# A change to a kernel

A Trainium2 kernel in raw Bass. Each change is traced through the code before it is run; then its result is given, and at the end why.

## The inputs

From the reference program:

~~~python
kernel_name = 'mk_adaln_d1_jaxref_r8_50d014'
~~~

The reference program's inputs, by name, type and shape:

~~~text
L0_attn_X: float32 [1, 1024, 256]
L0_attn_W_in: float32 [768, 256]
L0_attn_b_in: float32 [768]
L0_attn_W_out: float32 [256, 256]
L0_attn_b_out: float32 [256]
L0_ffn_w1: float32 [704, 256]
L0_ffn_w2: float32 [704, 256]
L0_ffn_w3: float32 [256, 704]
L0_c: float32 [1, 256]
L0_wmod: float32 [256, 1536]
~~~

## The kernel

This version passes the check below.

~~~python
from contextlib import ExitStack
import numpy as np
import concourse.bass as bass
from concourse import mybir
F32 = mybir.dt.float32
F32R = mybir.dt.float32r
ALU = mybir.AluOpType
ACT = mybir.ActivationFunctionType
P = 128
S, D = 1024, 256
TILES = S // P
KC = D // P
ROT = D // 2
HALF = ROT // 2
HID = 704
FULL = HID // P
REST = HID - FULL * P
HC = FULL + 1
NH = 2
PAIRS = TILES // 2
N = S // NH
KEEP_WARM = 4
WARM_UP = 10
EPS = 1e-5
MIN_NORM = 1e-12
QUANT_EPS = 1e-8
MIN_GATE = 0.25
SA, CA, GA, SB, CB, GB = range(6)
def adaln_block(nc, x_in, w_in_t, b_in, b_q_cols, w_out_t, b_out_cols, w1_t, w2_t, w3_t, c_cols, wmod,
                cos_tok, sin_tok, cos_feat, sin_feat, ident_in, out):
    ctx = ExitStack()
    early = ExitStack()
    with ctx:
        def sb(name, shape, dt=F32):
            return ctx.enter_context(nc.sbuf_tensor(name, shape, dt))
        def early_sb(name, shape, dt=F32):
            return early.enter_context(nc.sbuf_tensor(name, shape, dt))
        def sem(name):
            return ctx.enter_context(nc.semaphore(name))
        x = sb("x", [P, TILES, D])
        w1 = sb("w1", [P, KC, HID])
        w2 = sb("w2", [P, KC, HID])
        w3 = sb("w3", [P, HC, D])
        c = sb("c", [P, KC])
        bq = sb("bq", [P, KC])
        bo = sb("bo", [P, KC])
        ident = sb("ident", [P, P])
        ones = sb("ones", [P, P])
        ones_r = sb("ones_r", [P, 2 * D], F32R)
        minus_half = sb("minus_half", [P, 2])
        sig_c = sb("sig_c", [P, KC])
        silu_c = sb("silu_c", [P, KC])
        mod = sb("mod", [P, 6, KC])
        scale1 = sb("scale1", [P, KC])
        scale2 = sb("scale2", [P, KC])
        gate_sign = sb("gate_sign", [P, 2, KC])
        gate_neg = sb("gate_neg", [P, 2, KC])
        gate_size = sb("gate_size", [P, 2, KC])
        rows_src = sb("rows_src", [P, 4, KC])
        shift = sb("shift", [P, KC])
        rows = sb("rows", [P, 4, D])
        stats = sb("stats", [P, 2, TILES, 6])
        meanvar = sb("meanvar", [P, 2, TILES, 2])
        var_eps = sb("var_eps", [P, 2, TILES])
        neg_mean = sb("neg_mean", [P, 2, TILES])
        rstd = sb("rstd", [P, 2, TILES])
        neg_mean_rstd = sb("neg_mean_rstd", [P, 2, TILES])
        xn = sb("xn", [P, TILES, D])
        x1 = sb("x1", [P, TILES, D])
        hm = sb("hm", [P, KC, S])
        hm_hi = sb("hm_hi", [P, KC, S], F32R)
        hm_lo = sb("hm_lo", [P, KC, S], F32R)
        abs_sum = sb("abs_sum", [P, 4])
        thr = sb("thr", [P, 3])
        nthr = sb("nthr", [P, 3])
        below_a, below_b = sb("below_a", [P, HC * D]), sb("below_b", [P, HC * D])
        w12q = sb("w12q", [P, KC, 2 * HID], F32R)
        w3q = sb("w3q", [P, HC, D], F32R)
        w_in = early_sb("w_in", [P, KC, 3 * D])
        w_hi = early_sb("w_hi", [P, KC, 3 * D], F32R)
        w_lo = early_sb("w_lo", [P, KC, 3 * D], F32R)
        w_out = early_sb("w_out", [P, KC, D])
        wm = early_sb("wm", [P, KC, 6 * D])
        cosk = early_sb("cosk", [P, TILES, HALF])
        sink = early_sb("sink", [P, TILES, 2, HALF])
        cosq = early_sb("cosq", [P, S])
        sinq = early_sb("sinq", [P, S])
        brow = early_sb("brow", [P, 2 * D])
        brow_r = early_sb("brow_r", [P, 2 * D], F32R)
        kv_in = early_sb("kv_in", [P, TILES, 2 * D])
        sq_junk = early_sb("sq_junk", [P, D])
        ssq = early_sb("ssq", [P, TILES])
        ssq_min = early_sb("ssq_min", [P, TILES])
        rnorm = early_sb("rnorm", [P, TILES])
        kc = early_sb("kc", [P, 4, 2, HALF])
        ks = early_sb("ks", [P, 4, 2, HALF])
        kr = early_sb("kr", [P, 4, 2, HALF])
        kv = early_sb("kv", [P, TILES, D])
        kv_sum = early_sb("kv_sum", [P, 2, D])
        a = early_sb("a", [P, KC])
        wa = early_sb("wa", [P, KC, D])
        qc = early_sb("qc", [P, 2, N])
        qs = early_sb("qs", [P, 2, N])
        q = early_sb("q", [P, KC, S])
        early.close()
        sig = sb("sig", [P, 3, N])
        hid = sb("hid", [P, 3, N])
        hid_hi = sb("hid_hi", [P, HC, S], F32R)
        hid_lo = sb("hid_lo", [P, FULL, S], F32R)
        bank = [ctx.enter_context(nc.psum_tensor(f"bank{i}", [P, 512], F32)) for i in range(8)]
        misc = bank[7]
        MOD0, G0, GB_ROW = 0, 32, D
        kv_bank = [bank[(4, 5, 0, 1)[t % 4]] for t in range(TILES)]
        q_bank = [(bank[2], bank[3]), (bank[4], bank[5])]
        y_bank = [bank[0], bank[1], bank[6], bank[2]]
        turn_bank = [[bank[i] for i in (0, 1, 2, 3)], [bank[i] for i in (3, 0, 1, 0)]]
        up_bank = [(bank[4], bank[5]), (bank[6], bank[7]), (bank[2], bank[3])]
        down_bank = [bank[i] for i in (0, 1, 4, 5, 6, 7, 2, 3)]
        x_loaded = [sem(f"x_loaded{i}") for i in range(3)]
        c_loaded, ident_loaded, bcol_loaded, brow_loaded = (
            sem("c_loaded"), sem("ident_loaded"), sem("bcol_loaded"), sem("brow_loaded"))
        wm_a_loaded, wm_ga_loaded, wm_b_loaded = sem("wm_a_loaded"), sem("wm_ga_loaded"), sem("wm_b_loaded")
        w_kv_loaded, w_q_loaded, w_out_loaded = sem("w_kv_loaded"), sem("w_q_loaded"), sem("w_out_loaded")
        ropek_loaded, ropeq_loaded = [sem("cosk_loaded"), sem("sink_loaded")], [sem("cosq_loaded"), sem("sinq_loaded")]
        ffn_loaded = [sem("w1_loaded"), sem("w2_loaded"), sem("w3_loaded")]
        out_stored = sem("out_stored")
        brow_zeroed, exponent_set, ones_set = sem("brow_zeroed"), sem("exponent_set"), sem("ones_set")
        sig_c_ready, silu_ready = sem("sig_c_ready"), sem("silu_ready")
        mod_summed, mod_a_ready, mod_ga_ready, mod_b_ready = (
            sem("mod_summed"), sem("mod_a_ready"), sem("mod_ga_ready"), sem("mod_b_ready"))
        gate_parts, gate_sized, gate_ready, shift_ready, rows_src_ready = (
            sem("gate_parts"), sem("gate_sized"), sem("gate_ready"), sem("shift_ready"), sem("rows_src_ready"))
        rows_spread, rows_ready = sem("rows_spread"), sem("rows_ready")
        stats_ready, aggr_ready, var_ready, rstd_ready, norm_ready = (
            sem("stats_ready"), sem("aggr_ready"), sem("var_ready"), sem("rstd_ready"), sem("norm_ready"))
        xn_ready, turned, hm_ready, hm_hi_ready, hm_lo_ready = (
            sem("xn_ready"), sem("turned"), sem("hm_ready"), sem("hm_hi_ready"), sem("hm_lo_ready"))
        w_hi_ready, w_lo_ready, brow_hi_ready, brow_lo_ready = (
            sem("w_hi_ready"), sem("w_lo_ready"), sem("brow_hi_ready"), sem("brow_lo_ready"))
        kv_done, kv_in_ready, squares_done = sem("kv_done"), sem("kv_in_ready"), sem("squares_done")
        rope_k_parts, rope_k_ready, kv_pass_ready, kv_rot_ready = (
            sem("rope_k_parts"), sem("rope_k_ready"), sem("kv_pass_ready"), sem("kv_rot_ready"))
        ssq_min_ready, rnorm_ready, kv_summed = sem("ssq_min_ready"), sem("rnorm_ready"), sem("kv_summed")
        a_summed, a_ready, wa_ready = sem("a_summed"), sem("a_ready"), sem("wa_ready")
        q_rot_done, q_pass_done, qc_ready, qs_ready, q_rot_ready, q_pass_ready = (
            sem("q_rot_done"), sem("q_pass_done"), sem("qc_ready"), sem("qs_ready"), sem("q_rot_ready"),
            sem("q_pass_ready"))
        res_scaled, res_added, res_ready, y_done, x1_ready = (
            sem("res_scaled"), sem("res_added"), sem("res_ready"), sem("y_done"), sem("x1_ready"))
        abs_done, gamma_summed, thr_ready, sign_ready = (
            sem("abs_done"), sem("gamma_summed"), sem("thr_ready"), sem("sign_ready"))
        w1_below_ready, w2_below_ready, w3_below_ready = (
            sem("w1_below_ready"), sem("w2_below_ready"), sem("w3_below_ready"))
        quant_ready = sem("quant_ready")
        up_done, sig_ready, hid_ready, hid_hi_ready, hid_lo_ready = (
            sem("up_done"), sem("sig_ready"), sem("hid_ready"), sem("hid_hi_ready"), sem("hid_lo_ready"))
        down_done, ffn_scaled, out_ready = sem("down_done"), sem("ffn_scaled"), sem("out_ready")
        ORDER = [(h, j) for h in range(NH) for j in range(HC)]
        def cols(h):
            return slice(h * N, (h + 1) * N)
        def pair_cols(i):
            return slice(2 * i * P, 2 * (i + 1) * P)
        def below(i):
            buf, (_, k, n) = (below_a, below_b, below_a)[i], (w1, w2, w3)[i].shape
            return buf[:, 0:k * n].rearrange("p (k n) -> p k n", n=n)
        def unit_rows(j):
            return slice(0, P if j < FULL else REST)
        block = ctx.enter_context(nc.Block())
        @block.sync
        def _(sp):
            xv = x_in.rearrange("(p t) d -> p t d", t=TILES)
            wv = w_in_t.rearrange("(k p) n -> p k n", p=P)
            wmv = wmod.rearrange("(k p) n -> p k n", p=P)
            sp.dma_start(x[:, 0:2, :], xv[:, 0:2, :]).then_inc(x_loaded[0], 16)
            sp.dma_start(wm[:, :, 0:GA * D], wmv[:, :, 0:GA * D]).then_inc(wm_a_loaded, 16)
            sp.dma_start(w_in[:, :, 0:2 * D], wv[:, :, 0:2 * D]).then_inc(w_kv_loaded, 16)
            sp.dma_start(x[:, 2:4, :], xv[:, 2:4, :]).then_inc(x_loaded[1], 16)
            sp.dma_start(x[:, 4:8, :], xv[:, 4:8, :]).then_inc(x_loaded[2], 16)
            sp.dma_start(wm[:, :, GA * D:SB * D], wmv[:, :, GA * D:SB * D]).then_inc(wm_ga_loaded, 16)
            sp.dma_start(w1[:, :, :], w1_t.rearrange("(k p) n -> p k n", p=P)).then_inc(ffn_loaded[0], 16)
            sp.dma_start(cosk[:, :, :], cos_tok.rearrange("(p t) d -> p t d", t=TILES)).then_inc(ropek_loaded[0], 16)
            sp.dma_start(sink[:, :, :, :], sin_tok.rearrange("(p t) (a d) -> p t a d", t=TILES, a=2)
                         ).then_inc(ropek_loaded[1], 16)
            sp.dma_start(w_in[:, :, 2 * D:], wv[:, :, 2 * D:]).then_inc(w_q_loaded, 16)
            sp.dma_start(w2[:, :, :], w2_t.rearrange("(k p) n -> p k n", p=P)).then_inc(ffn_loaded[1], 16)
            sp.dma_start(cosq[:, :], cos_feat).then_inc(ropeq_loaded[0], 16)
            sp.dma_start(sinq[:, :], sin_feat).then_inc(ropeq_loaded[1], 16)
            sp.dma_start(w_out[:, :, :], w_out_t.rearrange("(k p) n -> p k n", p=P)).then_inc(w_out_loaded, 16)
            sp.dma_start(wm[:, :, SB * D:], wmv[:, :, SB * D:]).then_inc(wm_b_loaded, 16)
            sp.dma_start(w3[:, 0:FULL, :], w3_t[0:FULL * P, :].rearrange("(k p) n -> p k n", p=P)
                         ).then_inc(ffn_loaded[2], 16)
            for r in (0, REST):
                sp.dma_start(w3[r:r + REST, FULL, :], w3_t[FULL * P:, :]).then_inc(ffn_loaded[2], 16)
            ov = out.rearrange("(p t) d -> p t d", t=TILES)
            stores = [(0, 2), (2, 4), (4, 6), (6, 7), (7, 8)]
            for t0, t1 in stores:
                sp.wait_ge(out_ready, t1)
                sp.dma_start(ov[:, t0:t1, :], x[:, t0:t1, :]).then_inc(out_stored, 16)
            sp.wait_ge(out_stored, 16 * len(stores))
        @block.scalar
        def _(act):
            act.dma_start(c[:, :], c_cols).then_inc(c_loaded, 16)
            act.dma_start(ident[:, :], ident_in).then_inc(ident_loaded, 16)
            nc.scalar.preload_act_table(ACT.Sigmoid)
            act.wait_ge(c_loaded, 16)
            nc.scalar.activation(sig_c[:, :], c[:, :], ACT.Sigmoid).then_inc(sig_c_ready, 1)
            act.wait_ge(brow_zeroed, 1)
            for r in (0, 32):
                act.dma_start(brow[r:r + 1, :], b_in[:, 0:2 * D]).then_inc(brow_loaded, 16)
            act.dma_start(bq[:, :], b_q_cols).then_inc(bcol_loaded, 16)
            act.dma_start(bo[:, :], b_out_cols).then_inc(bcol_loaded, 16)
            def modulate(layer, i):
                n = layer * PAIRS + i
                act.wait_ge(turned, n + 1)
                shift_c, scale_c = (SA, scale1) if layer == 0 else (SB, scale2)
                if layer == 1:
                    act.wait_ge(hm_lo_ready, PAIRS)
                for k in range(KC):
                    nc.scalar.activation(hm[:, k, pair_cols(i)], turn_bank[layer][i][:, k * 2 * P:(k + 1) * 2 * P],
                                         ACT.Identity, bias=mod[:, shift_c, k:k + 1], scale=scale_c[:, k:k + 1]
                                         ).then_inc(hm_ready, 1)
            def norm_apply(layer, i):
                src = (x, x1)[layer]
                act.wait_ge(norm_ready, layer * PAIRS + i + 1)
                if layer == 1:
                    act.wait_ge(res_scaled, i + 1)
                for t in (2 * i, 2 * i + 1):
                    nc.scalar.activation(xn[:, t, :], src[:, t, :], ACT.Identity, bias=neg_mean_rstd[:, layer, t:t + 1],
                                         scale=rstd[:, layer, t:t + 1]).then_inc(xn_ready, 1)
            act.wait_ge(mod_a_ready, 2)
            modulate(0, 0)
            modulate(0, 1)
            act.wait_ge(brow_loaded, 32)
            nc.scalar.activation(brow_r[:, :], brow[:, :], ACT.Identity).then_inc(brow_hi_ready, 1)
            def spread_rows(i, src, r):
                act.wait_ge(rows_spread, i)
                nc.scalar.activation(rows[:, r, :], src, ACT.Identity).then_inc(rows_ready, 1)
            def abs_sums(i):
                act.wait_ge(ffn_loaded[i], 48 if i == 2 else 16)
                if i < 2:
                    parts = [(slice(0, P), slice(0, KC))]
                else:
                    act.wait_ge(w_lo_ready, 2)
                    parts = [(slice(0, P), slice(0, FULL)), (slice(0, REST), slice(FULL, HC))]
                for m, (rows_, chunks) in enumerate(parts):
                    magnitudes = below(i) if i < 2 else w_in[:, :, :].rearrange("p k (h n) -> p (k h) n", n=D)
                    nc.scalar.activation(magnitudes[rows_, chunks, :], (w1, w2, w3)[i][rows_, chunks, :], ACT.Abs,
                                         accum_out=abs_sum[rows_, i + m:i + m + 1]).then_inc(abs_done, 1)
            abs_sums(0)
            norm_apply(0, 2)
            norm_apply(0, 3)
            for t in range(TILES):
                act.wait_ge(kv_done, t + 1)
                nc.scalar.activation(kv_in[:, t, :], kv_bank[t][:, :], ACT.Identity).then_inc(kv_in_ready, 1)
                act.wait_ge(kv_in_ready, t + 1)
                if t > 0:
                    act.wait_ge(squares_done, t)
                nc.scalar.activation(sq_junk[:, :], kv_in[:, t, 0:D], ACT.Square,
                                     accum_out=ssq[:, t:t + 1]).then_inc(squares_done, 1)
                if t in (2, 3):
                    modulate(0, t)
                if t == 3:
                    for r in range(2):
                        spread_rows(1, bank[6][:, r * D:(r + 1) * D], r)
                if t == 6:
                    spread_rows(2, bank[3][:, 0:D], 2)
                if t == 3:
                    abs_sums(1)
            def q_pass(h):
                act.wait_ge(q_pass_done, h + 1)
                act.wait_ge(bcol_loaded, 32)
                nc.scalar.activation(q[:, 1, cols(h)], q_bank[h][1][:, :], ACT.Identity, bias=bq[:, 1:2]
                                     ).then_inc(q_pass_ready, 1)
            act.wait_ge(thr_ready, 4)
            act.wait_ge(abs_done, 2)
            nc.scalar.activation(below(1), w2[:, :, :], ACT.Sign, bias=nthr[:, 1:2], scale=-1.0).then_inc(sign_ready, 1)
            q_pass(0)
            act.wait_ge(sign_ready, 1)
            nc.scalar.activation(below(1), below(1), ACT.Relu).then_inc(w2_below_ready, 1)
            q_pass(1)
            abs_sums(2)
            norm_apply(1, 0)
            act.wait_ge(mod_b_ready, 2)
            modulate(1, 0)
            norm_apply(1, 1)
            modulate(1, 1)
            spread_rows(3, misc[:, GB_ROW:GB_ROW + D], 3)
            norm_apply(1, 2)
            norm_apply(1, 3)
            def hid_hi_part(n):
                h, j = ORDER[n]
                r = unit_rows(j)
                act.wait_ge(hid_ready, n + 1)
                nc.scalar.activation(hid_hi[r, j, cols(h)], hid[r, n % 3, :], ACT.Identity).then_inc(hid_hi_ready, 1)
            for n, (h, j) in enumerate(ORDER):
                r = unit_rows(j)
                act.wait_ge(up_done, n + 1)
                if n >= 3:
                    act.wait_ge(hid_ready, n - 2)
                nc.scalar.activation(sig[r, n % 3, :], up_bank[n % 3][0][r, :], ACT.Sigmoid).then_inc(sig_ready, 1)
                if n >= 1:
                    hid_hi_part(n - 1)
                if n in (2, 3):
                    modulate(1, n)
            hid_hi_part(len(ORDER) - 1)
        @block.vector
        def _(dve):
            nc.vector.memset(brow[:, :], 0.0).then_inc(brow_zeroed, 1)
            def norm_stats(layer, i):
                src = (x, x1)[layer]
                n = layer * TILES + 2 * i
                for t in (2 * i, 2 * i + 1):
                    nc.vector.bn_stats(stats[:, layer, t, :], src[:, t, :]).then_inc(stats_ready, 1)
                for m, t in enumerate((2 * i, 2 * i + 1)):
                    dve.wait_ge(stats_ready, n + m + 1)
                    nc.vector.bn_aggr(meanvar[:, layer, t, :], stats[:, layer, t, :]).then_inc(aggr_ready, 1)
                dve.wait_ge(aggr_ready, n + 2)
                nc.vector.tensor_scalar(var_eps[:, layer, 2 * i:2 * i + 2], meanvar[:, layer, 2 * i:2 * i + 2, 1],
                                        EPS, None, ALU.add).then_inc(var_ready, 1)
                nc.vector.tensor_scalar(neg_mean[:, layer, 2 * i:2 * i + 2], meanvar[:, layer, 2 * i:2 * i + 2, 0],
                                        -1.0, None, ALU.mult).then_inc(var_ready, 1)
            def norm_apply(i):
                dve.wait_ge(rstd_ready, i + 1)
                for t in (2 * i, 2 * i + 1):
                    nc.vector.tensor_scalar(xn[:, t, :], x[:, t, :], meanvar[:, 0, t, 0:1],
                                            rstd[:, 0, t:t + 1], ALU.subtract, ALU.mult).then_inc(xn_ready, 1)
            def split_hm(layer, i):
                n = layer * PAIRS + i + 1
                cs = pair_cols(i)
                dve.wait_ge(hm_ready, KC * n)
                nc.vector.tensor_copy(hm_hi[:, :, cs], hm[:, :, cs]).then_inc(hm_hi_ready, 1)
                dve.wait_ge(hm_hi_ready, n)
                nc.vector.tensor_tensor(hm_lo[:, :, cs], hm[:, :, cs], hm_hi[:, :, cs].bitcast(F32), ALU.subtract
                                        ).then_inc(hm_lo_ready, 1)
            def w_hi_part(cs):
                nc.vector.tensor_copy(w_hi[:, :, cs], w_in[:, :, cs]).then_inc(w_hi_ready, 1)
            def gate(n, v, r):
                g, s = mod[:, v, :], n
                nc.vector.tensor_scalar(gate_sign[:, s, :], g, 0.0, 2.0, ALU.is_ge, ALU.mult).then_inc(gate_parts, 1)
                nc.vector.tensor_scalar(gate_neg[:, s, :], g, -1.0, MIN_GATE, ALU.mult, ALU.max
                                        ).then_inc(gate_parts, 1)
                dve.wait_ge(gate_parts, 2 * n + 2)
                nc.vector.tensor_tensor(gate_size[:, s, :], gate_neg[:, s, :], g, ALU.max).then_inc(gate_sized, 1)
                dve.wait_ge(gate_sized, n + 1)
                nc.vector.scalar_tensor_tensor(rows_src[:, r, :], gate_sign[:, s, :], -1.0, gate_size[:, s, :],
                                               ALU.add, ALU.mult).then_inc(gate_ready, 1)
            def threshold(i):
                dve.wait_ge(gamma_summed, i + 1)
                for dst, sign in ((thr, 1), (nthr, -1)):
                    nc.vector.tensor_scalar(dst[:, i:i + 1], misc[:, G0 + i:G0 + i + 1], sign * 0.5 / (HID * D),
                                            sign * 0.5 * QUANT_EPS, ALU.mult, ALU.add).then_inc(thr_ready, 1)
            def misc_cols(v0, v1):
                return misc[:, MOD0 + v0 * KC:MOD0 + v1 * KC]
            dve.wait_ge(x_loaded[0], 16)
            norm_stats(0, 0)
            dve.wait_ge(sig_c_ready, 1)
            nc.vector.tensor_tensor(silu_c[:, :], c[:, :], sig_c[:, :], ALU.mult).then_inc(silu_ready, 1)
            norm_apply(0)
            dve.wait_ge(x_loaded[1], 16)
            norm_stats(0, 1)
            norm_apply(1)
            dve.wait_ge(mod_summed, 1)
            nc.vector.tensor_scalar(scale1[:, :], misc_cols(CA, GA), 1.0, None, ALU.add).then_inc(mod_a_ready, 1)
            nc.vector.tensor_copy(mod[:, SA, :], misc_cols(SA, CA)).then_inc(mod_a_ready, 1)
            dve.wait_ge(w_kv_loaded, 16)
            w_hi_part(slice(0, 2 * D))
            split_hm(0, 0)
            split_hm(0, 1)
            dve.wait_ge(x_loaded[2], 16)
            norm_stats(0, 2)
            norm_stats(0, 3)
            threshold(0)
            dve.wait_ge(mod_summed, 2)
            nc.vector.tensor_copy(mod[:, GA, :], misc_cols(GA, SB)).then_inc(mod_ga_ready, 1)
            dve.wait_ge(bcol_loaded, 32)
            dve.wait_ge(mod_a_ready, 2)
            nc.vector.tensor_tensor(shift[:, :], mod[:, SA, :], bo[:, :], ALU.add).then_inc(shift_ready, 1)
            dve.wait_ge(mod_ga_ready, 1)
            gate(0, GA, 2)
            dve.wait_ge(gate_ready, 1)
            dve.wait_ge(shift_ready, 1)
            nc.vector.tensor_tensor(rows_src[:, 0, :], rows_src[:, 2, :], scale1[:, :], ALU.mult
                                    ).then_inc(rows_src_ready, 1)
            nc.vector.tensor_tensor(rows_src[:, 1, :], rows_src[:, 2, :], shift[:, :], ALU.mult
                                    ).then_inc(rows_src_ready, 1)
            def quantise(i, k0, k1):
                w = (w1, w2, w3)[i]
                dst = w3q[:, k0:k1, :] if i == 2 else w12q[:, k0:k1, i * HID:(i + 1) * HID]
                dve.wait_ge(thr_ready, 2 * i + 2)
                dve.wait_ge((w1_below_ready, w2_below_ready, w3_below_ready)[i], 1)
                nc.vector.scalar_tensor_tensor(dst, w[:, k0:k1, :], thr[:, i:i + 1], below(i)[:, k0:k1, :],
                                               ALU.is_gt, ALU.subtract).then_inc(quant_ready, 1)
            def rope_k(i):
                ts, s = slice(2 * i, 2 * i + 2), slice(2 * i % 4, 2 * i % 4 + 2)
                dve.wait_ge(kv_in_ready, 2 * i + 2)
                if i == 0:
                    dve.wait_ge(ropek_loaded[0], 16)
                    dve.wait_ge(ropek_loaded[1], 16)
                if i >= 2:
                    dve.wait_ge(rope_k_ready, i - 1)
                kk = kv_in[:, ts, 0:ROT].rearrange("p t (a d) -> p t a d", a=2)
                nc.vector.tensor_tensor(kc[:, s, :, :], kk, cosk[:, ts, :].unsqueeze(2).to_broadcast([P, 2, 2, HALF]),
                                        ALU.mult).then_inc(rope_k_parts, 1)
                for e in range(2):
                    nc.vector.tensor_tensor(ks[:, s, e, :], kk[:, :, 1 - e, :], sink[:, ts, e, :], ALU.mult
                                            ).then_inc(rope_k_parts, 1)
                nc.vector.tensor_tensor(kv[:, ts, ROT:], kv_in[:, ts, ROT:D], kv_in[:, ts, D + ROT:], ALU.mult
                                        ).then_inc(kv_pass_ready, 1)
            def norm_guard(i):
                dve.wait_ge(squares_done, 2 * i + 2)
                nc.vector.tensor_scalar(ssq_min[:, 2 * i:2 * i + 2], ssq[:, 2 * i:2 * i + 2], MIN_NORM * MIN_NORM,
                                        None, ALU.max).then_inc(ssq_min_ready, 1)
            def times_v(i):
                s = slice(2 * i % 4, 2 * i % 4 + 2)
                dve.wait_ge(rope_k_ready, i + 1)
                nc.vector.tensor_tensor(kv[:, 2 * i:2 * i + 2, 0:ROT],
                                        kr[:, s, :, :].rearrange("p t a d -> p t (a d)"),
                                        kv_in[:, 2 * i:2 * i + 2, D:D + ROT], ALU.mult).then_inc(kv_rot_ready, 1)
            def sum_kv(i):
                dve.wait_ge(kv_rot_ready, i + 1)
                dve.wait_ge(kv_pass_ready, i + 1)
                dve.wait_ge(rnorm_ready, i + 1)
                for e in range(2):
                    t = 2 * i + e
                    if i == 0:
                        nc.vector.tensor_scalar(kv_sum[:, e, :], kv[:, t, :], rnorm[:, t:t + 1], None, ALU.mult
                                                ).then_inc(kv_summed, 1)
                    else:
                        dve.wait_ge(kv_summed, t - 1)
                        nc.vector.scalar_tensor_tensor(kv_sum[:, e, :], kv[:, t, :], rnorm[:, t:t + 1],
                                                       kv_sum[:, e, :], ALU.mult, ALU.add).then_inc(kv_summed, 1)
            rope_k(0)
            norm_guard(0)
            dve.wait_ge(w_q_loaded, 16)
            w_hi_part(slice(2 * D, 3 * D))
            split_hm(0, 2)
            times_v(0)
            sum_kv(0)
            quantise(0, 0, 1)
            rope_k(1)
            norm_guard(1)
            split_hm(0, 3)
            times_v(1)
            sum_kv(1)
            quantise(0, 1, 2)
            rope_k(2)
            norm_guard(2)
            times_v(2)
            rope_k(3)
            norm_guard(3)
            threshold(1)
            sum_kv(2)
            def q_cos(h):
                dve.wait_ge(q_rot_done, h + 1)
                nc.vector.scalar_tensor_tensor(qc[:, h, :], q_bank[h][0][:, :], bq[:, 0:1], cosq[:, cols(h)],
                                               ALU.add, ALU.mult).then_inc(qc_ready, 1)
            def q_sin(h):
                for a0, b0 in ((HALF, 0), (0, HALF)):
                    nc.vector.scalar_tensor_tensor(qs[b0:b0 + HALF, h, :], q_bank[h][0][a0:a0 + HALF, :],
                                                   bq[a0:a0 + HALF, 0:1], sinq[a0:a0 + HALF, cols(h)],
                                                   ALU.add, ALU.mult).then_inc(qs_ready, 1)
            for r in ropeq_loaded:
                dve.wait_ge(r, 16)
            q_cos(0)
            times_v(3)
            sum_kv(3)
            q_sin(0)
            dve.wait_ge(a_summed, 1)
            nc.vector.tensor_copy(a[:, :], bank[6][:, 0:KC]).then_inc(a_ready, 1)
            dve.wait_ge(a_ready, 1)
            dve.wait_ge(w_out_loaded, 16)
            dve.wait_ge(rows_ready, 3)
            for k in range(KC):
                nc.vector.scalar_tensor_tensor(wa[:, k, :], w_out[:, k, :], a[:, k:k + 1], rows[:, 2, :],
                                               ALU.mult, ALU.mult).then_inc(wa_ready, 1)
            dve.wait_ge(mod_summed, 3)
            nc.vector.tensor_copy(mod[:, SB:, :].rearrange("p v k -> p (v k)"), misc_cols(SB, 6)
                                  ).then_inc(mod_b_ready, 1)
            nc.vector.tensor_scalar(scale2[:, :], misc_cols(CB, GB), 1.0, None, ALU.add).then_inc(mod_b_ready, 1)
            q_cos(1)
            def add_y(i):
                dve.wait_ge(y_done, i + 1)
                dve.wait_ge(res_ready, i + 1)
                pair = x1[:, 2 * i:2 * i + 2, :].rearrange("p t d -> p (t d)")
                nc.vector.tensor_tensor(pair, y_bank[i][:, :], pair, ALU.add).then_inc(x1_ready, 1)
                dve.wait_ge(x1_ready, i + 1)
            add_y(0)
            norm_stats(1, 0)
            q_sin(1)
            add_y(1)
            norm_stats(1, 1)
            quantise(1, 0, 1)
            dve.wait_ge(mod_b_ready, 1)
            gate(1, GB, 3)
            threshold(2)
            split_hm(1, 0)
            quantise(1, 1, 2)
            split_hm(1, 1)
            for i in (2, 3):
                add_y(i)
                norm_stats(1, i)
            def product(n):
                h, j = ORDER[n]
                first, second = up_bank[n % 3]
                r = unit_rows(j)
                dve.wait_ge(sig_ready, n + 1)
                if n >= 3:
                    dve.wait_ge(hid_lo_ready, n - 2)
                    dve.wait_ge(hid_hi_ready, n - 2)
                src = second[:, :] if j < FULL else first[REST:P, :]
                nc.vector.tensor_tensor(hid[r, n % 3, :], src, sig[r, n % 3, :], ALU.mult).then_inc(hid_ready, 1)
            def hid_lo_part(n):
                h, j = ORDER[n]
                r = unit_rows(j)
                dve.wait_ge(hid_hi_ready, n + 1)
                lo = hid_lo[:, j, cols(h)] if j < FULL else hid_hi[REST:P, FULL, cols(h)]
                nc.vector.tensor_tensor(lo, hid[r, n % 3, :], hid_hi[r, j, cols(h)].bitcast(F32),
                                        ALU.subtract).then_inc(hid_lo_ready, 1)
            for n in range(len(ORDER)):
                product(n)
                if n >= 1:
                    hid_lo_part(n - 1)
                if n in (2, 3):
                    split_hm(1, n)
                if n == 6:
                    quantise(2, 0, HC)
            hid_lo_part(len(ORDER) - 1)
            dve.wait_ge(rows_ready, 4)
            for t in range(TILES):
                dve.wait_ge(down_done, t + 1)
                nc.vector.tensor_tensor(x[:, t, :], down_bank[t][:, 0:D], rows[:, 3, :], ALU.mult
                                        ).then_inc(ffn_scaled, 1)
                dve.wait_ge(ffn_scaled, t + 1)
                nc.vector.tensor_tensor(x[:, t, :], x[:, t, :], x1[:, t, :], ALU.add).then_inc(out_ready, 1)
        @block.gpsimd
        def _(pool):
            nc.gpsimd.memset(minus_half[:, :], -0.5).then_inc(exponent_set, 1)
            nc.gpsimd.memset(ones[:, :], 1.0).then_inc(ones_set, 1)
            nc.gpsimd.memset(ones_r[:, :].bitcast(F32), 1.0).then_inc(ones_set, 1)
            def inv_std(layer, i):
                pool.wait_ge(var_ready, 2 * (layer * PAIRS + i + 1))
                pair = slice(2 * i, 2 * i + 2)
                nc.gpsimd.tensor_tensor(rstd[:, layer, pair], var_eps[:, layer, pair], minus_half[:, :], ALU.pow
                                        ).then_inc(rstd_ready, 1)
                pool.wait_ge(rstd_ready, layer * PAIRS + i + 1)
                nc.gpsimd.tensor_tensor(neg_mean_rstd[:, layer, pair], neg_mean[:, layer, pair], rstd[:, layer, pair],
                                        ALU.mult).then_inc(norm_ready, 1)
            pool.wait_ge(exponent_set, 1)
            inv_std(0, 0)
            inv_std(0, 1)
            def w_lo_part(n, cs):
                pool.wait_ge(w_hi_ready, n)
                nc.gpsimd.tensor_tensor(w_lo[:, :, cs], w_in[:, :, cs], w_hi[:, :, cs].bitcast(F32), ALU.subtract
                                        ).then_inc(w_lo_ready, 1)
            w_lo_part(1, slice(0, 2 * D))
            pool.wait_ge(brow_hi_ready, 1)
            pool.wait_ge(w_lo_ready, 1)
            nc.gpsimd.tensor_tensor(brow_r[32:33, :], brow[32:33, :], brow_r[32:33, :].bitcast(F32), ALU.subtract
                                    ).then_inc(brow_lo_ready, 1)
            pool.wait_ge(brow_lo_ready, 1)
            inv_std(0, 2)
            inv_std(0, 3)
            def residual(i, *steps):
                ts = slice(2 * i, 2 * i + 2)
                def row(r):
                    return rows[:, r, :].unsqueeze(1).to_broadcast([P, 2, D])
                if 0 in steps:
                    if i == 0:
                        pool.wait_ge(rows_ready, 2)
                    pool.wait_ge(xn_ready, 2 * i + 2)
                    nc.gpsimd.tensor_tensor(x1[:, ts, :], xn[:, ts, :], row(0), ALU.mult).then_inc(res_scaled, 1)
                if 1 in steps:
                    pool.wait_ge(res_scaled, i + 1)
                    nc.gpsimd.tensor_tensor(x1[:, ts, :], x1[:, ts, :], x[:, ts, :], ALU.add).then_inc(res_added, 1)
                if 2 in steps:
                    pool.wait_ge(res_added, i + 1)
                    nc.gpsimd.tensor_tensor(x1[:, ts, :], x1[:, ts, :], row(1), ALU.add).then_inc(res_ready, 1)
            def rope_k_sum(i):
                s = slice(2 * i % 4, 2 * i % 4 + 2)
                pool.wait_ge(rope_k_parts, 3 * (i + 1))
                if i >= 2:
                    pool.wait_ge(kv_rot_ready, i - 1)
                nc.gpsimd.tensor_tensor(kr[:, s, :, :], kc[:, s, :, :], ks[:, s, :, :], ALU.add).then_inc(rope_k_ready, 1)
            def inv_norm(i):
                pool.wait_ge(ssq_min_ready, i + 1)
                nc.gpsimd.tensor_tensor(rnorm[:, 2 * i:2 * i + 2], ssq_min[:, 2 * i:2 * i + 2],
                                        minus_half[:, :], ALU.pow).then_inc(rnorm_ready, 1)
            def q_sum(h):
                pool.wait_ge(qc_ready, h + 1)
                pool.wait_ge(qs_ready, 2 * (h + 1))
                nc.gpsimd.tensor_tensor(q[:, 0, cols(h)], qc[:, h, :], qs[:, h, :], ALU.add).then_inc(q_rot_ready, 1)
            def flags_below(i):
                pool.wait_ge(thr_ready, 2 * i + 2)
                nc.gpsimd.tensor_scalar(below(i), (w1, w2, w3)[i][:, :, :], nthr[:, i:i + 1], None, ALU.is_lt
                                        ).then_inc((w1_below_ready, w2_below_ready, w3_below_ready)[i], 1)
            pool.wait_ge(abs_done, 1)
            flags_below(0)
            rope_k_sum(0)
            inv_norm(0)
            w_lo_part(2, slice(2 * D, 3 * D))
            residual(0, 0)
            rope_k_sum(1)
            inv_norm(1)
            residual(0, 1)
            rope_k_sum(2)
            inv_norm(2)
            residual(0, 2)
            rope_k_sum(3)
            inv_norm(3)
            residual(1, 0, 1)
            q_sum(0)
            residual(1, 2)
            q_sum(1)
            residual(2, 0, 1)
            inv_std(1, 0)
            residual(2, 2)
            inv_std(1, 1)
            residual(3, 0, 1, 2)
            inv_std(1, 2)
            inv_std(1, 3)
            pool.wait_ge(quant_ready, KC)
            flags_below(2)
        @block.tensor
        def _(pe):
            def mod_columns(v0, v1, signal=True):
                for m in range(v0 * KC, v1 * KC):
                    for k in range(KC):
                        last = nc.tensor.matmul(misc[:, MOD0 + m:MOD0 + m + 1], wm[:, k, m * P:(m + 1) * P],
                                                silu_c[:, k:k + 1], start=(k == 0), stop=(k == KC - 1))
                if signal:
                    last.then_inc(mod_summed, 1)
            def turn(layer, i, first=False):
                if first:
                    pe.wait_ge(ident_loaded, 16)
                pe.wait_ge(xn_ready, layer * TILES + 2 * i + 2)
                for k in range(KC):
                    for e in range(2):
                        at = (k * 2 + e) * P
                        last = nc.tensor.transpose(turn_bank[layer][i][:, at:at + P],
                                                   xn[:, 2 * i + e, k * P:(k + 1) * P], ident[:, :])
                last.then_inc(turned, 1)
            def kv_tiles(*tiles):
                def term(t, x_part, w_part, first=False):
                    for k in range(KC):
                        nc.tensor.matmul(kv_bank[t][:, :], x_part[:, k, t * P:(t + 1) * P], w_part[:, k, 0:2 * D],
                                         start=(first and k == 0), stop=False)
                for t in tiles:
                    if t in (2, 3):
                        pe.wait_ge(hm_ready, KC * (t - 1))
                    if t >= 4:
                        pe.wait_ge(kv_in_ready, t - 3)
                    pe.wait_ge(hm_hi_ready, t // 2 + 1)
                    pe.wait_ge(w_hi_ready, 1)
                    term(t, hm_hi, w_hi, first=True)
                for t in tiles:
                    pe.wait_ge(hm_lo_ready, t // 2 + 1)
                    term(t, hm_lo, w_hi)
                for t in tiles:
                    pe.wait_ge(w_lo_ready, 1)
                    term(t, hm_hi, w_lo)
                    pe.wait_ge(brow_lo_ready, 1)
                    nc.tensor.matmul(kv_bank[t][:, :], ones_r[:, 0:P], brow_r[:, :], start=False, stop=True
                                     ).then_inc(kv_done, 1)
            def spread(dst, r):
                for k in range(KC):
                    last = nc.tensor.transpose(dst[:, k * P:(k + 1) * P],
                                               rows_src[:, r, k:k + 1].to_broadcast([P, P]), ident[:, :])
                return last
            def gamma(i):
                pe.wait_ge(abs_done, i + 1)
                if i > 0:
                    pe.wait_ge(thr_ready, 2 * i)
                g = misc[:, G0 + i:G0 + i + 1]
                if i < 2:
                    nc.tensor.matmul(g, ones[:, :], abs_sum[:, i:i + 1], start=True, stop=True).then_inc(gamma_summed, 1)
                else:
                    pe.wait_ge(abs_done, 4)
                    nc.tensor.matmul(g, ones[:, :], abs_sum[:, 2:3], start=True, stop=False)
                    nc.tensor.matmul(g, ones[0:REST, :], abs_sum[0:REST, 3:4], start=False, stop=True
                                     ).then_inc(gamma_summed, 1)
            def keep_warm(n):
                pe.wait_ge(kv_in_ready, TILES)
                for _ in range(n):
                    nc.tensor.matmul(bank[1][:, :], ones_r[:, 0:P], ones_r[:, :], start=True, stop=True)
            pe.wait_ge(ones_set, 2)
            for _ in range(WARM_UP):
                nc.tensor.matmul(bank[6][:, :], ones_r[:, 0:P], ones_r[:, :], start=True, stop=True)
            pe.wait_ge(silu_ready, 1)
            pe.wait_ge(wm_a_loaded, 16)
            mod_columns(SA, GA)
            turn(0, 0, first=True)
            turn(0, 1)
            kv_tiles(0, 1)
            pe.wait_ge(wm_ga_loaded, 16)
            pe.wait_ge(mod_a_ready, 2)
            mod_columns(GA, SB)
            gamma(0)
            turn(0, 2)
            kv_tiles(2)
            turn(0, 3)
            pe.wait_ge(rows_src_ready, 2)
            spread(bank[6][:, 0:D], 0)
            spread(bank[6][:, D:2 * D], 1).then_inc(rows_spread, 1)
            kv_tiles(3)
            kv_tiles(4)
            kv_tiles(5)
            pe.wait_ge(hm_ready, KC * PAIRS)
            spread(bank[3][:, 0:D], 2).then_inc(rows_spread, 1)
            kv_tiles(6)
            kv_tiles(7)
            gamma(1)
            def q_part(h, m, done):
                cs = slice(2 * D + m * P, 2 * D + (m + 1) * P)
                terms = [(w_hi, hm_hi), (w_hi, hm_lo), (w_lo, hm_hi)]
                for i, (w, t) in enumerate(terms):
                    if i == 2:
                        pe.wait_ge(w_lo_ready, 2)
                    for k in range(KC):
                        last = nc.tensor.matmul(q_bank[h][m][:, :], w[:, k, cs], t[:, k, cols(h)],
                                                start=(i == 0 and k == 0), stop=(i == 2 and k == KC - 1))
                last.then_inc(done, 1)
            pe.wait_ge(w_hi_ready, 2)
            q_part(0, 0, q_rot_done)
            pe.wait_ge(rows_ready, 3)
            q_part(0, 1, q_pass_done)
            pe.wait_ge(kv_in_ready, 6)
            pe.wait_ge(wm_b_loaded, 16)
            pe.wait_ge(thr_ready, 4)
            mod_columns(SB, GB, False)
            q_part(1, 0, q_rot_done)
            mod_columns(GB, 6)
            q_part(1, 1, q_pass_done)
            pe.wait_ge(kv_summed, TILES)
            pe.wait_ge(rows_ready, 2)
            for m in range(KC):
                for e in range(2):
                    last = nc.tensor.matmul(bank[6][:, m:m + 1], kv_sum[:, e, m * P:(m + 1) * P], ones[:, 0:1],
                                            start=(e == 0), stop=(e == 1))
            last.then_inc(a_summed, 1)
            def y_pair(i):
                if i < 2:
                    pe.wait_ge(kv_in_ready, TILES)
                if i == 3:
                    pe.wait_ge(qs_ready, 2)
                pe.wait_ge(q_rot_ready, i // 2 + 1)
                pe.wait_ge(q_pass_ready, i // 2 + 1)
                for e in range(2):
                    for k in range(KC):
                        t = 2 * i + e
                        last = nc.tensor.matmul(y_bank[i][:, e * D:(e + 1) * D], q[:, k, t * P:(t + 1) * P],
                                                wa[:, k, :], start=(k == 0), stop=(k == KC - 1))
                last.then_inc(y_done, 1)
            keep_warm(KEEP_WARM)
            pe.wait_ge(wa_ready, KC)
            y_pair(0)
            y_pair(1)
            pe.wait_ge(mod_b_ready, 2)
            gamma(2)
            turn(1, 0)
            y_pair(2)
            pe.wait_ge(gate_ready, 2)
            pe.wait_ge(thr_ready, 6)
            spread(misc[:, GB_ROW:GB_ROW + D], 3).then_inc(rows_spread, 1)
            pe.wait_ge(x1_ready, 1)
            turn(1, 1)
            y_pair(3)
            def up(n):
                h, j = ORDER[n]
                if n >= 3:
                    pe.wait_ge(hid_ready, n - 2)
                if n == 1:
                    pe.wait_ge(rows_ready, 4)
                    pe.wait_ge(x1_ready, 3)
                if n == 2:
                    pe.wait_ge(x1_ready, 4)
                    pe.wait_ge(hm_ready, KC * (PAIRS + 1))
                c0 = (j * P, (FULL + 1 + j) * P)
                for m in range(2 if j < FULL else 1):
                    for i, t in enumerate((hm_hi, hm_lo)):
                        for k in range(KC):
                            last = nc.tensor.matmul(up_bank[n % 3][m][:, :], w12q[:, k, c0[m]:c0[m] + P],
                                                    t[:, k, cols(h)], start=(i == 0 and k == 0),
                                                    stop=(i == 1 and k == KC - 1))
                last.then_inc(up_done, 1)
            pe.wait_ge(quant_ready, 2 * KC)
            pe.wait_ge(hm_hi_ready, PAIRS + 2)
            pe.wait_ge(hm_lo_ready, PAIRS + 2)
            pe.wait_ge(qs_ready, 4)
            up(0)
            for n in range(1, len(ORDER)):
                if n == 2:
                    pe.wait_ge(x1_ready, 2)
                    turn(1, 2)
                if n == 3:
                    pe.wait_ge(hm_ready, KC * (PAIRS + 2))
                    turn(1, 3)
                if n == HC:
                    pe.wait_ge(hm_hi_ready, 2 * PAIRS)
                    pe.wait_ge(hm_lo_ready, 2 * PAIRS)
                up(n)
            pe.wait_ge(quant_ready, 2 * KC + 1)
            pe.wait_ge(hm_ready, KC * 2 * PAIRS)
            for t in range(TILES):
                if t == 2:
                    pe.wait_ge(hid_ready, len(ORDER) - 2)
                if t == 4:
                    pe.wait_ge(hid_ready, len(ORDER) - 1)
                if t == 6:
                    pe.wait_ge(hid_ready, len(ORDER))
                for j in range(HC):
                    n = HC * (t // (TILES // NH)) + j + 1
                    pe.wait_ge(hid_hi_ready, n)
                    if j == FULL:
                        pe.wait_ge(hid_lo_ready, n)
                    last = nc.tensor.matmul(down_bank[t][:, 0:D], hid_hi[:, j, t * P:(t + 1) * P], w3q[:, j, :],
                                            start=(j == 0), stop=(j == FULL))
                    if j < FULL:
                        pe.wait_ge(hid_lo_ready, n)
                        nc.tensor.matmul(down_bank[t][:, 0:D], hid_lo[:, j, t * P:(t + 1) * P], w3q[:, j, :],
                                         start=False, stop=False)
                last.then_inc(down_done, 1)
def rope_tables():
    inv_freq = (np.float32(1.0) / np.float32(10000.0) ** (np.arange(0, ROT, 2, dtype=np.float32) / np.float32(ROT)))
    freqs = np.arange(S, dtype=np.float32)[:, None] * inv_freq.astype(np.float32)[None, :]
    return np.cos(freqs).astype(np.float32), np.sin(freqs).astype(np.float32)
def kernel(**inputs):
    import concourse.bacc as bacc
    from concourse.bass_utils import run_bass_kernel_spmd
    g = {n: np.asarray(v) for n, v in inputs.items()}
    order = np.concatenate([np.arange(0, ROT, 2), np.arange(1, ROT, 2), np.arange(ROT, D)])
    rows_q, rows_k, rows_v = order, D + order, 2 * D + order
    kvq = np.concatenate([rows_k, rows_v, rows_q])
    cos, sin = rope_tables()
    token = np.arange(S).reshape(P, TILES).T.reshape(-1)
    hid2 = np.concatenate([np.arange(FULL * P, HID), np.arange(FULL * P)])
    arrays = {
        "x_in": g["L0_attn_X"][0],
        "w_in_t": g["L0_attn_W_in"][kvq].T,
        "b_in": g["L0_attn_b_in"][kvq][None, :],
        "b_q_cols": g["L0_attn_b_in"][rows_q].reshape(KC, P).T,
        "w_out_t": g["L0_attn_W_out"].T[order],
        "b_out_cols": g["L0_attn_b_out"].reshape(KC, P).T,
        "w1_t": g["L0_ffn_w1"].T,
        "w2_t": g["L0_ffn_w2"][hid2].T,
        "w3_t": g["L0_ffn_w3"].T,
        "c_cols": g["L0_c"].reshape(KC, P).T,
        "wmod": g["L0_wmod"],
        "cos_tok": cos,
        "sin_tok": np.concatenate([-sin, sin], axis=1),
        "cos_feat": np.concatenate([cos[token].T, cos[token].T], axis=0),
        "sin_feat": np.concatenate([sin[token].T, -sin[token].T], axis=0),
        "ident_in": np.eye(P, dtype=np.float32),
    }
    arrays = {n: np.ascontiguousarray(v) for n, v in arrays.items()}
    nc = bacc.Bacc("TRN2", target_bir_lowering=False, num_devices=1)
    args = [nc.dram_tensor(n, v.shape, mybir.dt.from_np(v.dtype), kind="ExternalInput").ap()
            for n, v in arrays.items()]
    out = nc.dram_tensor("out", (S, D), F32, kind="ExternalOutput").ap()
    adaln_block(nc, *args, out)
    r = run_bass_kernel_spmd(nc, [arrays], core_ids=[0])
    return np.asarray(r.results[0]["out"]).reshape(1, S, D)
~~~

## The check

Each version is built for the chip and then run in the instruction-level simulator with its race detector on. The run must end, and the outputs must be finite and agree with the reference within bounds. A version can fail by a data race, a semaphore race, a deadlock, NaN or inf, wrong values, a read of memory that it has not written, or a refusal by the build. The simulator fills memory that was never written with NaN and refuses most reads of bytes that still belong to an earlier tile. The race detector takes semaphore waits and drains, with what follows from them, as order. Queue order serves between TensorE's matmuls and transposes, except in the row-tile case below; on another engine it does not order a compute instruction's write after an earlier compute instruction's read, whatever the distance. It also counts as data races, when nothing orders them, two engines on one PSUM bank and 32-partition quadrant, reads included; two matmuls from different row tiles of one tiling mode into one bank and quadrant; and two Pool instructions in which different Q7 cores both read or both write the same 16 partitions, the cores being counted from each operand's start partition. A wait on an engine's compute instruction covers its earlier compute instructions. Most reads of SBUF or PSUM bytes last written under another tensor's name are refused, padding included.

## Change 1, to the kernel above

~~~diff
--- before.py
+++ after.py
@@ -20,7 +20,7 @@
 PAIRS = TILES // 2
 N = S // NH
 KEEP_WARM = 4
-WARM_UP = 10
+WARM_UP = 12
 EPS = 1e-5
 MIN_NORM = 1e-12
 QUANT_EPS = 1e-8
@@ -227,6 +227,8 @@
                 for t in (2 * i, 2 * i + 1):
                     nc.scalar.activation(xn[:, t, :], src[:, t, :], ACT.Identity, bias=neg_mean_rstd[:, layer, t:t + 1],
                                          scale=rstd[:, layer, t:t + 1]).then_inc(xn_ready, 1)
+            act.wait_ge(w_kv_loaded, 16)
+            nc.scalar.activation(w_hi[:, :, 0:2 * D], w_in[:, :, 0:2 * D], ACT.Identity).then_inc(w_hi_ready, 1)
             act.wait_ge(mod_a_ready, 2)
             modulate(0, 0)
             modulate(0, 1)
@@ -332,8 +334,6 @@
                 dve.wait_ge(hm_hi_ready, n)
                 nc.vector.tensor_tensor(hm_lo[:, :, cs], hm[:, :, cs], hm_hi[:, :, cs].bitcast(F32), ALU.subtract
                                         ).then_inc(hm_lo_ready, 1)
-            def w_hi_part(cs):
-                nc.vector.tensor_copy(w_hi[:, :, cs], w_in[:, :, cs]).then_inc(w_hi_ready, 1)
             def gate(n, v, r):
                 g, s = mod[:, v, :], n
                 nc.vector.tensor_scalar(gate_sign[:, s, :], g, 0.0, 2.0, ALU.is_ge, ALU.mult).then_inc(gate_parts, 1)
@@ -358,12 +358,10 @@
             norm_apply(0)
             dve.wait_ge(x_loaded[1], 16)
             norm_stats(0, 1)
-            norm_apply(1)
             dve.wait_ge(mod_summed, 1)
             nc.vector.tensor_scalar(scale1[:, :], misc_cols(CA, GA), 1.0, None, ALU.add).then_inc(mod_a_ready, 1)
             nc.vector.tensor_copy(mod[:, SA, :], misc_cols(SA, CA)).then_inc(mod_a_ready, 1)
-            dve.wait_ge(w_kv_loaded, 16)
-            w_hi_part(slice(0, 2 * D))
+            norm_apply(1)
             split_hm(0, 0)
             split_hm(0, 1)
             dve.wait_ge(x_loaded[2], 16)
@@ -432,7 +430,7 @@
             rope_k(0)
             norm_guard(0)
             dve.wait_ge(w_q_loaded, 16)
-            w_hi_part(slice(2 * D, 3 * D))
+            nc.vector.tensor_copy(w_hi[:, :, 2 * D:], w_in[:, :, 2 * D:]).then_inc(w_hi_ready, 1)
             split_hm(0, 2)
             times_v(0)
             sum_kv(0)
@@ -478,6 +476,7 @@
                                   ).then_inc(mod_b_ready, 1)
             nc.vector.tensor_scalar(scale2[:, :], misc_cols(CB, GB), 1.0, None, ALU.add).then_inc(mod_b_ready, 1)
             q_cos(1)
+            q_sin(1)
             def add_y(i):
                 dve.wait_ge(y_done, i + 1)
                 dve.wait_ge(res_ready, i + 1)
@@ -486,15 +485,14 @@
                 dve.wait_ge(x1_ready, i + 1)
             add_y(0)
             norm_stats(1, 0)
-            q_sin(1)
+            quantise(1, 0, 1)
             add_y(1)
             norm_stats(1, 1)
-            quantise(1, 0, 1)
             dve.wait_ge(mod_b_ready, 1)
             gate(1, GB, 3)
             threshold(2)
+            quantise(1, 1, 2)
             split_hm(1, 0)
-            quantise(1, 1, 2)
             split_hm(1, 1)
             for i in (2, 3):
                 add_y(i)
@@ -611,10 +609,11 @@
             q_sum(0)
             residual(1, 2)
             q_sum(1)
-            residual(2, 0, 1)
+            residual(2, 0)
             inv_std(1, 0)
+            residual(2, 1)
+            inv_std(1, 1)
             residual(2, 2)
-            inv_std(1, 1)
             residual(3, 0, 1, 2)
             inv_std(1, 2)
             inv_std(1, 3)
@@ -678,18 +677,17 @@
                     nc.tensor.matmul(g, ones[:, :], abs_sum[:, 2:3], start=True, stop=False)
                     nc.tensor.matmul(g, ones[0:REST, :], abs_sum[0:REST, 3:4], start=False, stop=True
                                      ).then_inc(gamma_summed, 1)
-            def keep_warm(n):
-                pe.wait_ge(kv_in_ready, TILES)
+            def keep_warm(dst, n):
                 for _ in range(n):
-                    nc.tensor.matmul(bank[1][:, :], ones_r[:, 0:P], ones_r[:, :], start=True, stop=True)
+                    nc.tensor.matmul(dst[:, :], ones_r[:, 0:P], ones_r[:, :], start=True, stop=True)
             pe.wait_ge(ones_set, 2)
-            for _ in range(WARM_UP):
-                nc.tensor.matmul(bank[6][:, :], ones_r[:, 0:P], ones_r[:, :], start=True, stop=True)
+            keep_warm(bank[6], WARM_UP)
+            turn(0, 0, first=True)
             pe.wait_ge(silu_ready, 1)
             pe.wait_ge(wm_a_loaded, 16)
             mod_columns(SA, GA)
-            turn(0, 0, first=True)
             turn(0, 1)
+            keep_warm(bank[6], KEEP_WARM)
             kv_tiles(0, 1)
             pe.wait_ge(wm_ga_loaded, 16)
             pe.wait_ge(mod_a_ready, 2)
@@ -728,8 +726,6 @@
             pe.wait_ge(thr_ready, 4)
             mod_columns(SB, GB, False)
             q_part(1, 0, q_rot_done)
-            mod_columns(GB, 6)
-            q_part(1, 1, q_pass_done)
             pe.wait_ge(kv_summed, TILES)
             pe.wait_ge(rows_ready, 2)
             for m in range(KC):
@@ -737,6 +733,8 @@
                     last = nc.tensor.matmul(bank[6][:, m:m + 1], kv_sum[:, e, m * P:(m + 1) * P], ones[:, 0:1],
                                             start=(e == 0), stop=(e == 1))
             last.then_inc(a_summed, 1)
+            mod_columns(GB, 6)
+            q_part(1, 1, q_pass_done)
             def y_pair(i):
                 if i < 2:
                     pe.wait_ge(kv_in_ready, TILES)
@@ -750,20 +748,18 @@
                         last = nc.tensor.matmul(y_bank[i][:, e * D:(e + 1) * D], q[:, k, t * P:(t + 1) * P],
                                                 wa[:, k, :], start=(k == 0), stop=(k == KC - 1))
                 last.then_inc(y_done, 1)
-            keep_warm(KEEP_WARM)
             pe.wait_ge(wa_ready, KC)
-            y_pair(0)
-            y_pair(1)
+            for i in range(3):
+                y_pair(i)
             pe.wait_ge(mod_b_ready, 2)
             gamma(2)
             turn(1, 0)
-            y_pair(2)
+            y_pair(3)
             pe.wait_ge(gate_ready, 2)
             pe.wait_ge(thr_ready, 6)
             spread(misc[:, GB_ROW:GB_ROW + D], 3).then_inc(rows_spread, 1)
             pe.wait_ge(x1_ready, 1)
             turn(1, 1)
-            y_pair(3)
             def up(n):
                 h, j = ORDER[n]
                 if n >= 3:
~~~

### Trace

1. Hunks in order.
- `WARM_UP` 12: bank 6.
- ScalarE writes `w_hi[:, :, 0:512]` from `w_in`: `w_kv_loaded`, `w_hi_ready`.
- `w_hi_part` removed.
- VectorE `norm_apply(1)` moved behind the `scale1`/`mod` reads of bank 7; its `w_kv_loaded` wait and copy removed.
- Second `w_hi` copy inlined, columns 512:768.
- `q_sin(1)` moved ahead of `add_y(0)`: bank 4, `qs_ready`.
- `quantise(1, …)` calls moved earlier: `w12q`, `below_b`, `quant_ready`.
- Pool residual steps of pair 2 interleaved with `inv_std(1, 0/1)`.
- `keep_warm` takes a bank and loses its `kv_in_ready` wait; `turn(0, 0)` before `mod_columns`; four warm matmuls into bank 6.
- `mod_columns(GB, 6)` (bank 7) and `q_part(1, 1)` (bank 5) moved behind the `a` sums (bank 6).
- Late `keep_warm` removed; `y_pair(2)` (bank 6) and `y_pair(3)` (bank 2) moved earlier.

2. ScalarE write of `w_hi`. The input is SBUF fp32 `[128, 2, 512]`, the output 4-byte float32r in SBUF, both with dim 0 as partition. The function is `Identity`, which the Trainium skill, "ScalarE: Activation LUTs", lists as filler in every table set, so it is present under the preloaded sigmoid set. `act.wait_ge(w_kv_loaded, 16)` is the full count of a single DMA. Could ScalarE round differently from the old copy and shift values? `w_lo = w_in - w_hi.bitcast(F32)` is formed from the bytes actually written, and `term(t, hm_hi, w_lo)` adds it back.

3. `w_hi_ready` now has two incrementing engines. Can `wait_ge(w_hi_ready, 1)` be met by the VectorE copy? That copy follows `rope_k(0)` with `dve.wait_ge(kv_in_ready, 2)`, a wait on later ScalarE instructions, which covers the activation. Those instructions also wait on `kv_done`, which follows TensorE's own wait for 1 and `w_lo_ready` 1, itself behind Pool's wait for 1. Value 1 is always ScalarE's; value 2 means both.

4. Removed `dve.wait_ge(w_kv_loaded, 16)`. VectorE now reads only `w_in[:, :, 512:]`, behind `w_q_loaded`. Pool's `w_lo_part(1)` reads columns 0:512 behind `w_hi_ready` 1, which follows the load. `abs_sums(2)` later overwrites `w_in` on ScalarE, the engine that now reads it; `act.wait_ge(w_lo_ready, 2)` follows `w_hi_ready` 2 and so orders that write after the read.

5. Start-up. TensorE: `ones_set` 2, 12 matmuls, `turn(0, 0)` with `ident_loaded` 16 and `xn_ready` 2. VectorE's `norm_apply(0)` needs `sig_c_ready` and `rstd_ready` 1, neither from TensorE. `silu_ready` is raised before it. `mod_columns(SA, GA)` gives `mod_summed` 1; VectorE reads bank 7, `mod_a_ready` reaches 2, and `norm_apply(1)` (`rstd_ready` 2, `meanvar` behind `aggr_ready` 4) brings `xn_ready` to 4, releasing `turn(0, 1)`. ScalarE's new wait is on a DMA only. ScalarE's increments 5 to 8 of `xn_ready` follow `modulate(0, 1)`, behind `turned` 2, hence behind count 4. No cycle and no ambiguous count.

6. `keep_warm(bank[6], 4)` without a wait. Who else touches bank 6 then? The first non-TensorE access is `spread_rows(1, bank[6]…)` behind `rows_spread` 1, raised by later transposes. The Trainium skill, "PSUM — Partial Sum Buffer", states that matmuls start and complete in program order. Each warm matmul has `start=True` over all 512 columns and 128 partitions, so data and written-bits after 16 of them equal those after one. `ones_r` is written behind `ones_set` 2.

7. Middle of the TensorE stream. `kv_summed` 8 needs `sum_kv(3)`, after `q_cos(0)` with `q_rot_done` 1, already raised. The `a` sums write bank 6 behind `rows_ready` 3. `mod_columns(GB, 6)` writes bank 7 columns 10, 11: the last VectorE read there is `threshold(1)`, covered by `pe.wait_ge(thr_ready, 4)`; the next is behind `mod_summed` 3, still raised by this call. Each column's group, k = 0 then 1, stays unbroken. `q_part(1, 1)` writes bank 5, last read as `kv_bank[5]`, covered by `kv_in_ready` 6. Meanwhile VectorE reads banks 6, 7 and 4 only.

8. Removed late `keep_warm`. Its `kv_in_ready` 8 wait is repeated in `y_pair` under `if i < 2`, guarding banks 0 and 1 (`kv_bank[6]`, `kv_bank[7]`).

9. `y_pair(2)` into bank 6. Is VectorE's `tensor_copy(a, bank[6][:, 0:KC])` finished? `dve.wait_ge(a_ready, 1)` precedes the `wa` writes, and `pe.wait_ge(wa_ready, KC)` precedes the loop. It needs `q_rot_ready` 2: `q_sum(1)` wants `qc_ready` 2 and `qs_ready` 4, both now raised before `add_y(0)`, needing only `mod_summed` 3 and `q_rot_done` 2. `q_sin(1)` reads bank 4 behind the wait in `q_cos(1)`, and writes `qs[:, 1]`, which neither neighbour touches. `q_pass_ready` 2 needs `q_pass_done` 2, issued before the loop. All are satisfiable.

10. `gamma(2)`, `turn(1, 0)`, `y_pair(3)`. Bank 7 is written behind `mod_b_ready` 2; `abs_done` 4 comes after `q_pass(1)`. `turn(1, 0)` writes bank 3, last read by `q_pass(0)`, covered by `q_pass_ready`. It needs `xn_ready` 10: `y_done` 1 and `res_ready` 1, `add_y(0)`, `var_ready` 10, `inv_std(1, 0)`, `norm_ready` 5. `y_pair(3)` writes bank 2, read by `q_cos(0)` and `q_sin(0)`; `pe.wait_ge(qs_ready, 2)` covers both. The waits it now precedes (`gate_ready` 2, `thr_ready` 6, `x1_ready` 1) guard banks 7 and 0, not 2.

11. VectorE tail. `quantise(1, 0, 1)` waits `thr_ready` 4 and `w2_below_ready` 1, raised by ScalarE before `q_pass(1)`. `quant_ready` still counts w1, w1, w2, w2, w3, matching waits 2, 4, 5. `threshold(2)` needs `gamma_summed` 3, issued before TensorE's wait for `thr_ready` 6. `split_hm(1, 0)` overwrites `hm_hi` behind `hm_ready` 10, behind `turned` 5, later than every `q_part`.

12. Pool order. `residual(2, 0)` gives `res_scaled` 3; `residual(2, 1)` waits for 3 and gives `res_added` 3; `residual(2, 2)` waits for 3. `inv_std(1, 1)` needs `var_ready` 12, so `add_y(1)` with `res_ready` 2, raised by `residual(1, 2)` earlier. `add_y(2)` needs `res_ready` 3, which follows without depending on it. All these operands start at partition 0, so the cores map alike.

13. Reused SBUF. `sig`, `hid`, `hid_hi`, `hid_lo` may overlay the early buffers; their first write is behind `up_done` 1. The moved readers of `wm`, `w_hi`, `w_lo`, `q`, `wa` are TensorE instructions before `up(0)`; `q_sin(1)` is covered by `qs_ready` 4. `up(1)` and `up(2)` keep `x1_ready` 3 and 4 for banks 6 and 2. No allocation changes.

14. Weighing. No race, cycle or wrong count was found. The riskiest new accesses are the two-engine `w_hi_ready`, closed by `dve.wait_ge(kv_in_ready, 2 * i + 2)` in `rope_k(0)`, and the earlier write of bank 6 by `y_pair(2)`, closed by `pe.wait_ge(wa_ready, KC)`. The version is expected to pass.

Verdict before the run: it passes the check (chance of passing: 90 in 100).

### Result

The version passed the check.

## Why change 1 passed

A near version deadlocked:

~~~text
DeadlockException: Deadlock detected!
simulate(): machine quiescent with 45 timeline(s) still parked — deadlock:
  core 0 I-311: parked on SemWait { wait: SyncWait { sync_type: semaphore, id: 144, ant_name: Some("hm_ready"), wait_mode: sem_ge_imm, wait_value: Some(4), wait_reg: None }, receive_overhead_ns: 7 }
[cut]
~~~

From that version to this one:

~~~diff
--- before.py
+++ after.py
@@ -228,4 +228,6 @@
                     nc.scalar.activation(xn[:, t, :], src[:, t, :], ACT.Identity, bias=neg_mean_rstd[:, layer, t:t + 1],
                                          scale=rstd[:, layer, t:t + 1]).then_inc(xn_ready, 1)
+            act.wait_ge(w_kv_loaded, 16)
+            nc.scalar.activation(w_hi[:, :, 0:2 * D], w_in[:, :, 0:2 * D], ACT.Identity).then_inc(w_hi_ready, 1)
             act.wait_ge(mod_a_ready, 2)
             modulate(0, 0)
@@ -333,6 +335,4 @@
                 nc.vector.tensor_tensor(hm_lo[:, :, cs], hm[:, :, cs], hm_hi[:, :, cs].bitcast(F32), ALU.subtract
                                         ).then_inc(hm_lo_ready, 1)
-            def w_hi_part(cs):
-                nc.vector.tensor_copy(w_hi[:, :, cs], w_in[:, :, cs]).then_inc(w_hi_ready, 1)
             def gate(n, v, r):
                 g, s = mod[:, v, :], n
@@ -362,6 +362,4 @@
             nc.vector.tensor_scalar(scale1[:, :], misc_cols(CA, GA), 1.0, None, ALU.add).then_inc(mod_a_ready, 1)
             nc.vector.tensor_copy(mod[:, SA, :], misc_cols(SA, CA)).then_inc(mod_a_ready, 1)
-            dve.wait_ge(w_kv_loaded, 16)
-            w_hi_part(slice(0, 2 * D))
             norm_apply(1)
             split_hm(0, 0)
@@ -433,5 +431,5 @@
             norm_guard(0)
             dve.wait_ge(w_q_loaded, 16)
-            w_hi_part(slice(2 * D, 3 * D))
+            nc.vector.tensor_copy(w_hi[:, :, 2 * D:], w_in[:, :, 2 * D:]).then_inc(w_hi_ready, 1)
             split_hm(0, 2)
             times_v(0)
@@ -689,7 +687,7 @@
             pe.wait_ge(wm_a_loaded, 16)
             mod_columns(SA, GA)
+            turn(0, 1)
             keep_warm(bank[6], KEEP_WARM)
             kv_tiles(0, 1)
-            turn(0, 1)
             pe.wait_ge(wm_ga_loaded, 16)
             pe.wait_ge(mod_a_ready, 2)
~~~

The start-up chain was the weakest place. `kv_tiles(0, 1)` runs over tiles 0 and 1, and both need only pair 0: `hm_hi_ready` 1 and `hm_lo_ready` 1. VectorE's `split_hm(0, 1)` then waits `hm_ready` for `KC * n` = 4, which ScalarE raises in `modulate(0, 1)` behind `turned` 2. That count comes from `turn(0, 1)`, issued here before `kv_tiles(0, 1)`.

The near version issued `turn(0, 1)` after `kv_tiles(0, 1)`. That call ends with `pe.wait_ge(brow_lo_ready, 1)`. Pool raises `brow_lo_ready` only behind `brow_hi_ready` 1, and ScalarE raises that only after `modulate(0, 1)`. So TensorE waited on Pool, Pool on ScalarE, and ScalarE on `turned` 2, which stood later in TensorE's own stream. `hm_ready` stopped at 2. The message shows I-311 parked on `hm_ready` for 4, likely the wait in `split_hm(0, 1)`, a victim of the cycle; the other parked waits are cut.

The rule comes from the code: no wait may stand ahead of an instruction of the same stream on which its increment depends. The line that keeps it is `turn(0, 1)` ahead of `kv_tiles(0, 1)`, an order the original kernel also had. The pass is the simulator's; the chip was not run.

The trace in hindsight. The forecast was right. One clause of step 7 is false: VectorE does not read only banks 6, 7 and 4 in that window, since `q_sin(0)` follows `sum_kv(3)` and may still be reading bank 2. This is harmless, because the moved calls write banks 7 and 5. Step 5 decided it: `norm_apply(1)` brings `xn_ready` to 4 and releases `turn(0, 1)`, giving `turned` 2 before `kv_tiles(0, 1)`. It stopped short of the chain `brow_hi_ready`, `brow_lo_ready`, which makes that position necessary, and step 14 did not rank this order among the risks. Steps 3, 9 and 10 closed the two-engine `w_hi_ready` count and banks 6 and 2 with the right waits. Step 2 assumed, without a cited rule, that ScalarE may write float32r; the build accepted it and the values agreed in the simulator. Step 13's overlay of `sig` and `hid` on early buffers was a guess about allocation; no read was refused.

To carry over. When TensorE calls are reordered around a helper with waits inside it, follow each inner wait (here `brow_lo_ready` in `kv_tiles`) back through the other engines' streams, and check that none depends on a TensorE increment such as `turned` issued later.
